# A change to a kernel

A Trainium2 kernel in Tile for eight cores. Each change is traced through the code before it is run; then its result is given, and at the end why.

## The inputs

From the reference program:

~~~python
kernel_name = 'mk_conv_preact_d2_conv_nchw32_a29c12'
~~~

The reference program's inputs, by name, type and shape, before any split over the cores:

~~~text
x: bfloat16 [16, 32, 256, 256]
L0_conv_w_c1: bfloat16 [8, 32]
L0_conv_w_c2: bfloat16 [128, 8]
L0_conv_weight1: bfloat16 [4, 32, 32, 3, 3]
L0_conv_weight2: bfloat16 [4, 32, 32, 3, 3]
L0_conv_weight3: bfloat16 [4, 32, 32, 3, 3]
L1_conv_weight: bfloat16 [32, 32, 64, 64]
L1_conv_bias: bfloat16 [32, 1, 1]
~~~

## The kernel

This version passes the check below.

~~~python
import numpy as np
from concourse import mybir, bass
from concourse.bass import RemoteDMATransfer, Dst
from concourse.libnrt import PhysicalAddress, get_dma_mask_from_physical, logical_to_physical_core_id
from concourse.kernels.custom_comms.mesh import tile_mesh_alltoall_device
BF = mybir.dt.bfloat16
F32 = mybir.dt.float32
ALU = mybir.AluOpType
ACTF = mybir.ActivationFunctionType
AX = mybir.AxisListType
GROUPS = [list(range(8))]
WP = 260
NI = 2
def input_shard_spec():
    return {"x": (("core_a", "core_b", "hbm"), None, None, None)}
def _tables():
    t = {}
    cm = np.arange(128) % 32
    p2 = np.arange(128) % 32
    t["a1"] = np.concatenate(
        [(p2[:, None] // 2 == cm[None, :] // 2) / 8.0, (p2[:, None] == cm[None, :]) / 4.0], 1)
    t["id128"] = np.eye(128)
    t["i4"] = (p2[:, None] == np.arange(32)[None, :]) * 1.0
    t["m4"] = (np.arange(128)[:, None] // 32 == np.arange(4)[None, :]) * 1.0
    k = np.arange(64)
    kh = (k // 8) * 8 + (k % 2) * 4 + (k % 8) // 2 + 96
    kw = np.arange(64) + 96
    h = np.arange(256)
    ah = 2 * np.pi * ((h[:, None] * kh[None, :]) % 256) / 256
    bw = 2 * np.pi * ((h[:, None] * kw[None, :]) % 256) / 256
    f1 = np.concatenate([np.cos(ah), np.sin(ah)], 1)
    t["f1"] = f1.reshape(128, 2, 128).reshape(128, 256)
    f2c = np.concatenate([np.cos(bw), np.sin(bw)], 1)
    f2s = np.concatenate([-np.sin(bw), np.cos(bw)], 1)
    f2 = np.stack([f2c, f2s], 1).reshape(2, 128, 2, 128)
    t["f2"] = f2.transpose(1, 0, 2, 3).reshape(128, 512)
    cb = np.stack([np.cos(bw) + np.sin(bw), np.cos(bw) - np.sin(bw)], 0)
    t["cb"] = cb.transpose(2, 0, 1).reshape(64, 512)
    g = np.stack([np.cos(ah), np.sin(ah)], 0).reshape(2, 128, 2, 64)
    t["gm"] = g.transpose(0, 3, 2, 1).reshape(128, 256)
    return {n: np.ascontiguousarray(a, dtype=np.float32) for n, a in t.items()}
def kernel(tc, ins, outs):
    nc = tc.nc
    x, out = ins["x"], outs[0]
    w5 = ins["L1_conv_weight"]
    V, S, G, T = nc.vector, nc.scalar, nc.gpsimd, nc.tensor
    pid = nc.sync.partition_id()
    with tc.tile_pool(name="dram", bufs=1, space=bass.MemoryType.DRAM) as dp, \
         tc.tile_pool(name="sb", bufs=1) as sp, \
         tc.tile_pool(name="psc", bufs=3, space=bass.MemoryType.PSUM) as psc, \
         tc.tile_pool(name="psl", bufs=2, space=bass.MemoryType.PSUM) as psl:
        def conv_ps():
            return psc.tile([128, 4, 256], F32, name="cps", tag="cps")
        def l1_ps():
            return psl.tile([128, 512], F32, name="lps", tag="lps")
        raws = {}
        def load_chunk(i, q, engines):
            h = q // 2
            if q % 2 == 0:
                raws[i, h] = sp.tile([128, 32, WP], BF, name="raw", tag="big", bufs=4)
            t = raws[i, h]
            v = x[i].rearrange("c (m g) w -> g c m w", g=4)
            o = (q % 2) * 16
            for g in range(4):
                engines[g % len(engines)].dma_start(
                    out=t[32 * g:32 * g + 32, o:o + 16, 2:258], in_=v[g, :, q * 16:q * 16 + 16, :])
        for q in range(4):
            load_chunk(0, q, [nc.sync])
        dum = sp.tile([128, 2], F32, name="dum")
        V.memset(dum[:], 1.0)
        S.activation(dum[:, 1:2], dum[:, 0:1], ACTF.Sqrt)
        tab = {n: nc.inline_tensor(a, name="tab_" + n) for n, a in _tables().items()}
        def const(n, dt, shape):
            t = sp.tile(shape, dt, name="c_" + n)
            G.dma_start(t[:], tab[n][:])
            return t
        a1 = const("a1", F32, [128, 256])
        wc1b = sp.tile([32, 8], BF, name="wc1b")
        G.dma_start(out=wc1b[:], in_=ins["L0_conv_w_c1"].rearrange("k c -> c k"))
        wc2b = sp.tile([8, 4, 32], BF, name="wc2b")
        wc2v = ins["L0_conv_w_c2"].rearrange("(o e) k -> k e o", e=4)
        for e in range(4):
            G.dma_start(out=wc2b[:, e, :], in_=wc2v[:, e, :])
        m4 = const("m4", F32, [128, 4])
        i4 = const("i4", BF, [128, 32])
        wnat = []
        for ci, nm in enumerate(("L0_conv_weight1", "L0_conv_weight2", "L0_conv_weight3")):
            t = sp.tile([128, 288], BF, name=f"wnat{ci}")
            nc.sync.dma_start(out=t[:], in_=ins[nm].rearrange("e o c a b -> (e o) (c a b)"))
            wnat.append(t)
        biasb = sp.tile([128, 1], BF, name="biasb")
        for g in range(4):
            nc.sync.dma_start(out=biasb[32 * g:32 * g + 32, :], in_=ins["L1_conv_bias"].rearrange("o a b -> o (a b)"))
        Z = sp.tile([128, 260], BF, name="Z")
        V.memset(Z[:], 0.0)
        def ring(n, r):
            t = sp.tile([128, r, WP], BF, name=n)
            if n != "xB":
                G.memset(t[:, :, 0:2], 0.0)
                G.memset(t[:, :, 258:260], 0.0)
            return t
        xB, g1, d1, g2, d2 = ring("xB", 8), ring("g1", 12), ring("d1", 12), ring("g2", 8), ring("d2", 12)
        Wc = [sp.tile([128, 3, 3, 2, 32], BF, name=f"Wc{i}") for i in range(NI)]
        for i in range(NI):
            G.memset(Wc[i][:], 0.0)
        f1 = const("f1", BF, [128, 256])
        f2 = const("f2", BF, [128, 512])
        id128 = const("id128", BF, [128, 128])
        cb = const("cb", BF, [64, 512])
        gm = const("gm", BF, [128, 256])
        ND, NA = 20, 4
        bnst = [sp.tile([128, 32, 6], F32, name=f"bnst{i}") for i in range(NI)]
        acc = [sp.tile([128, 2, 4], F32, name=f"acc{i}") for i in range(NI)]
        def stats_dve(i, q, k):
            t, o = raws[i, q // 2], (q % 2) * 16
            V.bn_stats(bnst[i][:, q * 5 + k, :], t[:, o + 2 * k:o + 2 * k + 2, 2:258])
        def stats_act(i, q):
            t, o = raws[i, q // 2], (q % 2) * 16
            src = t[:, o + 10:o + 16, 2:258]
            j1 = sp.tile([128, 6, 256], BF, name="junk", tag="recv1")
            S.activation(j1[:], src, ACTF.Copy, accum_out=acc[i][:, 0, q:q + 1])
            S.activation(j1[:], src, ACTF.Square, accum_out=acc[i][:, 1, q:q + 1])
        gns, cbias = [], []
        def rsqrt(a):
            V.tensor_scalar(a, a, 1e-5, None, ALU.add)
            S.activation(a, a, ACTF.Sqrt)
            S.activation(dum[:, 1:2], dum[:, 0:1], ACTF.Exp)
            V.reciprocal(a, a)
        def weights(i):
            mv = sp.tile([128, 2], F32, name=f"mv{i}")
            V.bn_aggr(mv[:], bnst[i][:, 0:ND, :])
            s2 = sp.tile([128, 2], F32, name=f"s2_{i}")
            sa = sp.tile([128, 2], F32, name=f"sa_{i}")
            V.reduce_sum(sa[:], acc[i][:], axis=AX.X)
            V.tensor_tensor(s2[:, 1:2], mv[:, 0:1], mv[:, 0:1], ALU.mult)
            V.tensor_tensor(s2[:, 1:2], s2[:, 1:2], mv[:, 1:2], ALU.add)
            V.tensor_copy(s2[:, 0:1], mv[:, 0:1])
            V.tensor_scalar(s2[:], s2[:], 40.0 / 64.0, None, ALU.mult)
            V.scalar_tensor_tensor(s2[:], sa[:], 1.0 / 16384.0, s2[:], ALU.mult, ALU.add)
            ps = l1_ps()
            T.matmul(ps[:, 0:2], a1[:, 0:128], s2[:], start=True, stop=True)
            T.matmul(ps[:, 2:3], a1[:, 128:256], s2[:, 0:1], start=True, stop=True)
            yield
            gs = sp.tile([128, 3], F32, name=f"gs{i}")
            V.tensor_copy(gs[:], ps[:, 0:3])
            gn = sp.tile([128, 2], F32, name=f"gn{i}")
            gap = sp.tile([128, 1], F32, name=f"gap{i}")
            V.tensor_copy(gn[:, 0:1], gs[:, 0:1])
            V.tensor_tensor(gn[:, 1:2], gs[:, 0:1], gs[:, 0:1], ALU.mult)
            V.tensor_tensor(gn[:, 1:2], gs[:, 1:2], gn[:, 1:2], ALU.subtract)
            rsqrt(gn[:, 1:2])
            V.tensor_scalar(gap[:], gs[:, 2:3], gn[:, 0:1], gn[:, 1:2], ALU.subtract, ALU.mult)
            gns.append(gn)
            ps2 = l1_ps()
            T.matmul(ps2[0:8, 0:1], wc1[:], gap[0:32, :], start=True, stop=True)
            yield
            hT = sp.tile([8, 1], F32, name=f"hT{i}")
            V.tensor_scalar(hT[:], ps2[0:8, 0:1], 0.0, None, ALU.max)
            ps3 = l1_ps()
            for g in range(4):
                for e in range(4):
                    T.matmul(ps3[32 * g:32 * g + 32, e:e + 1], wc2[:, e], hT[:], start=True, stop=True)
            yield
            mx = sp.tile([128, 1], F32, name=f"mx{i}")
            V.reduce_max(mx[:], ps3[:, 0:4], axis=AX.X)
            lg = sp.tile([128, 4], F32, name=f"lg{i}")
            V.tensor_scalar(lg[:], ps3[:, 0:4], mx[:], None, ALU.subtract)
            ex = sp.tile([128, 4], F32, name=f"ex{i}")
            sm = sp.tile([128, 1], F32, name=f"sm{i}")
            S.activation(ex[:], lg[:], ACTF.Exp, scale=1.0 / 30.0)
            for h in range(2):
                zv = Z[:, 0:64].rearrange("p (j w) -> p j w", w=2)
                V.tensor_scalar(raws[i, h][:, :, 0:2], zv, gn[:, 0:1], None, ALU.add)
                V.tensor_scalar(raws[i, h][:, :, 258:260], zv, gn[:, 0:1], None, ALU.add)
            V.reduce_sum(sm[:], ex[:], axis=AX.X)
            V.reciprocal(sm[:], sm[:])
            V.tensor_tensor(ex[:], ex[:], m4[:], ALU.mult)
            cf = sp.tile([128, 1], F32, name=f"cf{i}")
            V.reduce_sum(cf[:], ex[:], axis=AX.X)
            V.tensor_tensor(cf[:], cf[:], sm[:], ALU.mult)
            D = sp.tile([128, 32], BF, name=f"D{i}")
            V.tensor_scalar(D[:], i4[:], cf[:], None, ALU.mult)
            mb = sp.tile([128, 2], BF, name=f"mb{i}")
            V.tensor_copy(mb[:, 0:1], gn[:, 0:1])
            V.tensor_tensor(mb[:, 1:2], gn[:, 0:1], mb[:, 0:1], ALU.subtract)
            yield
            pw = conv_ps()
            for ci in range(3):
                wv = wnat[ci][:].rearrange("p (c k) -> p c k", k=9)
                for r in range(2):
                    for ky in range(3):
                        g = ky + r
                        for kx in range(3):
                            o = (kx * 2 + r) * 32
                            T.matmul(pw[32 * g:32 * g + 32, ci, o:o + 32], wv[:, :, ky * 3 + kx], D[:],
                                     start=True, stop=True)
            pv = pw[:, 0:3, 0:192].rearrange("p i (k r o) -> p i k r o", k=3, r=2)
            for pr, r in ((slice(0, 96), 0), (slice(32, 64), 1), (slice(64, 128), 1)):
                V.tensor_scalar(Wc[i][pr, 0, :, r, :], pv[pr, 0, :, r, :], gn[pr, 1:2], None, ALU.mult)
            for ci in (1, 2):
                for pr, r in ((slice(0, 96), 0), (slice(32, 64), 1), (slice(64, 128), 1)):
                    S.copy(Wc[i][pr, ci, :, r, :], pv[pr, ci, :, r, :])
            yield
            pb = l1_ps()
            for half in range(2):
                for dx in range(3):
                    T.matmul(pb[64 * half:64 * half + 64, 0:2], Wc[i][:, 0, dx].rearrange("p r o -> p (r o)"), mb[:],
                             start=(dx == 0), stop=(dx == 2))
            yield
            cbi = sp.tile([128, 1], F32, name=f"cbi{i}")
            V.reduce_sum(cbi[:], pb[:, 0:2], axis=AX.X)
            V.tensor_scalar(cbi[:], cbi[:], -1.0, None, ALU.mult)
            cbias.append(cbi)
        def first_stats():
            for q in range(4):
                for k in range(5):
                    stats_dve(0, q, k)
                stats_act(0, q)
        bias = sp.tile([128, 1], F32, name="bias")
        V.tensor_copy(bias[:], biasb[:])
        wc1 = sp.tile([32, 8], F32, name="wc1")
        V.tensor_copy(wc1[:], wc1b[:])
        wc2 = sp.tile([8, 4, 32], F32, name="wc2")
        V.tensor_copy(wc2[:], wc2b[:])
        nbias = sp.tile([128, 1], F32, name="nbias")
        V.tensor_scalar(nbias[:], bias[:], -1.0, None, ALU.mult)
        W2 = sp.tile([128, 4, 64, 64], BF, name="W2")
        G.memset(W2[:], 0.0)
        def build_w2(hf):
            wn = sp.tile([128, 2, 32, 64], BF, name="wn", tag="av")
            for s2 in range(2):
                for s in (2 * hf, 2 * hf + 1):
                    nc.sync.dma_start(out=wn[32 * s2:32 * s2 + 32, s % 2],
                                      in_=w5[:, :, bass.ds(pid * 8 + (4 * s2 + s), 1), :].rearrange("c o x y -> c o (x y)"))
                    if s2 or s:
                        row = 64 - pid * 8 - (4 * s2 + s)
                    else:
                        row = ((8 - pid) % 8) * 8
                    nc.sync.dma_start(out=wn[64 + 32 * s2:96 + 32 * s2, s % 2],
                                      in_=w5[:, :, bass.ds(row, 1), :].rearrange("c o x y -> c o (x y)"))
            for s2 in range(2):
                for s in (2 * hf, 2 * hf + 1):
                    G.tensor_copy(W2[32 * s2:32 * s2 + 32, s, :, 32 * s2:32 * s2 + 32],
                                  wn[32 * s2:32 * s2 + 32, s % 2].rearrange("c o y -> c y o"))
                    pr = slice(64 + 32 * s2, 96 + 32 * s2)
                    sv = wn[pr, s % 2].rearrange("c o y -> c y o")
                    G.tensor_copy(W2[pr, s, 0:1, 32 * s2:32 * s2 + 32], sv[:, 0:1, :])
                    G.tensor_copy(W2[pr, s, 1:64, 32 * s2:32 * s2 + 32], sv[:, 63:0:-1, :])
        def segs(j0, j1, *mods):
            j = j0
            while j < j1:
                n = min([j1 - j] + [m - (j + off) % m for off, m in mods])
                yield j, n
                j += n
        def load_res(i, v):
            xr = sp.tile([128, 8, 256], BF, name="xr", tag="xr", bufs=3)
            vr = x[i][:, 1:253, :].rearrange("c (m g) w -> g c m w", g=4)
            lo, hi = max(8 * v, 1), min(8 * v + 8, 64)
            if hi > lo:
                for g in range(4):
                    nc.sync.dma_start(out=xr[32 * g:32 * g + 32, lo - 8 * v:hi - 8 * v, :],
                                      in_=vr[g, :, lo - 1:hi - 1, :])
            if v == 0:
                nc.sync.dma_start(out=xr[96:128, 0, :], in_=x[i, :, 0, :])
            if v == 8:
                for g in range(3):
                    nc.sync.dma_start(out=xr[32 * g:32 * g + 32, 0, :], in_=x[i, :, 253 + g, :])
            return xr
        def make_xb(i, u):
            lo, hi = max(4 * u, 1), min(4 * u + 4, 65)
            for j, n in segs(lo, hi, (-1, 32)):
                S.copy(xB[0:64, j % 8:j % 8 + n, :], raws[i, (j - 1) // 32][64:128, (j - 1) % 32:(j - 1) % 32 + n, :])
            lo, hi = 4 * u, min(4 * u + 4, 64)
            if hi > lo:
                V.tensor_copy(xB[64:128, lo % 8:lo % 8 + hi - lo, :], raws[i, lo // 32][0:64, lo % 32:lo % 32 + hi - lo, :])
            mean = gns[i][:, 0:1]
            if u == 0:
                V.tensor_scalar(xB[0:64, 0, :], Z[0:64, :], mean[0:64], None, ALU.add)
            if u == 16:
                V.tensor_scalar(xB[64:128, 0, :], Z[64:128, :], mean[64:128], None, ALU.add)
        def mms(i, ci, u, A, B, bmax):
            ps = conv_ps()
            for b in range(2):
                j0 = 4 * u + 2 * b
                if j0 > 64:
                    break
                hi = min(j0 + 2, 65)
                ha, hb = A(max(j0, 1), hi), B(j0, min(hi, bmax + 1))
                for k in range(max(len(ha), len(hb))):
                    for dx in range(3):
                        w = Wc[i][:, ci, dx].rearrange("p r o -> p (r o)")
                        for half, hs in ((0, ha), (1, hb)):
                            if k < len(hs):
                                j, n, t, o = hs[k]
                                T.matmul(ps[64 * half:64 * half + 64, j - 4 * u:j - 4 * u + n, :], w,
                                         t[:, o:o + n, 1 + dx:257 + dx], start=(dx == 0), stop=(dx == 2))
            return ps
        def src_ring(t, r):
            return lambda a, b: [(j, n, t, j % r) for j, n in segs(a, b, (0, r))]
        def src_raw(i):
            return lambda a, b: [(j, n, raws[i, (j - 1) // 32], (j - 1) % 32) for j, n in segs(a, b, (-1, 32))]
        def conv1(i, u):
            ps = mms(i, 0, u, src_raw(i), src_ring(xB, 8), 64)
            cbi = cbias[i]
            def ev(pr, j, n):
                S.activation(g1[pr, j % 12:j % 12 + n, 2:258], ps[pr, j - 4 * u:j - 4 * u + n, :], ACTF.Identity,
                             bias=cbi[pr, :])
            if u == 0:
                ev(slice(0, 128), 1, 3)
                ev(slice(96, 128), 0, 1)
                V.memset(g1[64:96, 0, 2:258], 0.0)
            elif u < 16:
                ev(slice(0, 128), 4 * u, 4)
            else:
                ev(slice(0, 96), 64, 1)
                V.memset(g1[96:128, 64 % 12, 2:258], 0.0)
            if u < 16:
                o = 4 * u % 12
                V.tensor_copy(d1[0:64, o:o + 4, :], g1[64:128, o:o + 4, :])
            for j, n in segs(max(4 * u, 1), min(4 * u + 4, 65), (0, 12), (-1, 12)):
                V.tensor_copy(d1[64:128, (j - 1) % 12:(j - 1) % 12 + n, :], g1[0:64, j % 12:j % 12 + n, :])
        def conv2(i, u):
            ps = mms(i, 1, u, src_ring(g1, 12), src_ring(d1, 12), 63)
            if u == 0:
                S.copy(g2[:, 1:4, 2:258], ps[:, 1:4, :])
                S.copy(g2[64:128, 0, 2:258], ps[64:128, 0, :])
                V.memset(g2[0:64, 0, 2:258], 0.0)
            elif u < 16:
                o = 4 * u % 8
                S.copy(g2[:, o:o + 4, 2:258], ps[:])
            else:
                S.copy(g2[0:64, 0, 2:258], ps[0:64, 0, :])
                V.memset(g2[64:128, 0, 2:258], 0.0)
            for j, n in segs(max(4 * u, 1), min(4 * u + 4, 65), (0, 8), (0, 12)):
                V.tensor_copy(d2[64:128, j % 12:j % 12 + n, :], g2[0:64, j % 8:j % 8 + n, :])
            if u < 16:
                for j, n in segs(4 * u, 4 * u + 4, (0, 8), (1, 12)):
                    V.tensor_copy(d2[0:64, (j + 1) % 12:(j + 1) % 12 + n, :], g2[64:128, j % 8:j % 8 + n, :])
        x1d = [dp.tile([32, 65, 4, 256], BF, name=f"x1d{i}", addr_space="Local") for i in range(NI)]
        st2 = [sp.tile([128, 2, 18], F32, name=f"st2_{i}") for i in range(NI)]
        for i in range(NI):
            G.memset(st2[i][:], 0.0)
        def conv3(i, u, xr):
            ps = mms(i, 2, u, src_ring(d2, 12), src_ring(g2, 8), 64)
            dv = x1d[i][:].rearrange("c j g w -> g c j w")
            o = 4 * (u % 2)
            def add(pr, s, col):
                t = xr[pr, s.start + o:s.stop + o, :]
                V.scalar_tensor_tensor(t, ps[pr, s, :], bias[pr, :], t, ALU.add, ALU.add,
                                       accum_out=st2[i][pr, 0, col:col + 1])
                jk = sp.tile([128, 4, 256], BF, name="jk", tag="jk")
                S.activation(jk[pr, s, :], t, ACTF.Square, bias=nbias[pr, :], accum_out=st2[i][pr, 1, col:col + 1])
            if u == 0:
                add(slice(0, 128), slice(1, 4), 0)
                add(slice(96, 128), slice(0, 1), 17)
            elif u < 16:
                add(slice(0, 128), slice(0, 4), u)
            else:
                add(slice(0, 96), slice(0, 1), 16)
            if u == 1:
                for g in range(4):
                    nc.sync.dma_start(out=dv[g, :, 1:8, :], in_=xr[32 * g:32 * g + 32, 1:8, :])
                nc.sync.dma_start(out=dv[3, :, 0, :], in_=xr[96:128, 0, :])
            elif u == 16:
                for g in range(3):
                    nc.sync.dma_start(out=dv[g, :, 64, :], in_=xr[32 * g:32 * g + 32, 0, :])
            elif u % 2 == 1:
                v = u // 2
                for g in range(4):
                    nc.sync.dma_start(out=dv[g, :, 8 * v:8 * v + 8, :], in_=xr[32 * g:32 * g + 32, :, :])
        x1T = {}
        def load_x1t(i, hc, e):
            if e == 0:
                x1T[i, hc] = sp.tile([128, 16, 2, 256], BF, name="x1T", tag="big", bufs=4)
            src = x1d[i][:].rearrange("c j g w -> c (j g) w")[:, 3:259, :].rearrange("c (p t) w -> p c t w", t=2)
            nc.sync.dma_start(out=x1T[i, hc][16 * e:16 * e + 16], in_=src[16 * e:16 * e + 16, 16 * hc:16 * hc + 16])
        xrs = {}
        def conv_all(hook, piece):
            for t in range(17 + 17 + 3):
                for i in range(NI):
                    s = t - 17 * i
                    if not 0 <= s < 20:
                        continue
                    if s == 0:
                        make_xb(i, 0)
                    if s < 17:
                        conv1(i, s)
                        if s + 1 < 17:
                            make_xb(i, s + 1)
                        piece()
                    if 0 <= s - 2 < 17:
                        conv2(i, s - 2)
                        piece()
                    if 0 <= s - 3 < 17:
                        conv3(i, s - 3, xrs[i, (s - 3) // 2])
                        piece()
                    if s % 2 == 1 and s // 2 <= 8:
                        xrs[i, s // 2] = load_res(i, s // 2)
                    done = (s - 4) // 2 if s < 19 else 8
                    was = (s - 5) // 2
                    for hc, first in ((0, 12), (1, 17)):
                        if s >= first:
                            for e in range(0 if s == first else was, done):
                                load_x1t(i, hc, e)
                hook(t)
        r2s = {}
        def gn2(i):
            s2 = sp.tile([128, 2], F32, name=f"s22_{i}")
            V.reduce_sum(s2[:], st2[i][:], axis=AX.X)
            V.tensor_scalar(s2[:], s2[:], 1.0 / 16384.0, None, ALU.mult)
            V.tensor_tensor(s2[:, 0:1], s2[:, 0:1], bias[:], ALU.subtract)
            ps = l1_ps()
            T.matmul(ps[:, 0:2], a1[:, 0:128], s2[:], start=True, stop=True)
            yield
            gs = sp.tile([128, 2], F32, name=f"gs2{i}")
            V.tensor_copy(gs[:], ps[:, 0:2])
            r2 = sp.tile([128, 1], F32, name=f"r2{i}")
            V.tensor_tensor(r2[:], gs[:, 0:1], gs[:, 0:1], ALU.mult)
            V.tensor_tensor(r2[:], gs[:, 1:2], r2[:], ALU.subtract)
            rsqrt(r2[:])
            V.tensor_scalar(r2[:], r2[:], 1.0 / 65536.0, None, ALU.mult)
            r2s[i] = r2
        AT, spec, recv1, mixed, recv2, Tp, Vt = ({} for _ in range(7))
        def st1(i, c0):
            if c0 == 0:
                AT[i] = sp.tile([128, 2, 128, 32], BF, name="AT", tag="av")
            xt = x1T[i, c0 // 16]
            ps = l1_ps()
            pv = ps[:].rearrange("p (a c k) -> p a c k", a=2, c=2)
            for wt in range(2):
                for c in range(2):
                    for t in range(2):
                        T.matmul(pv[:, wt, c, :], xt[:, c0 % 16 + c, t, wt * 128:wt * 128 + 128],
                                 f1[:, t * 128:t * 128 + 128], start=(t == 0), stop=(t == 1))
            o = AT[i][:, :, :, c0:c0 + 2]
            iv = pv.rearrange("p a c k -> p a k c")
            if c0 % 4 == 0:
                S.copy(o, iv)
            else:
                V.tensor_copy(o, iv)
        f2v = f2[:].rearrange("p (a b f) -> p a b f", a=2, b=2)
        def st2p(i, q0):
            if q0 == 0:
                spec[i] = sp.tile([128, 8, 256], BF, name="spec", tag="spec")
            ps = l1_ps()
            for q in range(8):
                for e in range(2):
                    n = 0
                    for wt in range(2):
                        for cs in range(2):
                            k0 = cs * 64 + 2 * (q0 + q)
                            T.matmul(ps[64 * e:64 * e + 64, q * 64:q * 64 + 64],
                                     AT[i][:, wt, k0:k0 + 2, :].rearrange("p s c -> p (s c)"),
                                     f2v[:, wt, cs, 64 * e:64 * e + 64], start=(n == 0), stop=(n == 3))
                            n += 1
            o = spec[i][:, q0 // 4:q0 // 4 + 2, :].rearrange("p a f -> p (a f)")
            S.activation(o, ps[:], ACTF.Copy, scale=r2s[i][:])
        def a2a1(i):
            recv1[i] = sp.tile([128, 8, 256], BF, name="recv1", tag="recv1")
            tile_mesh_alltoall_device(tc, recv1[i][:], spec[i][:], replica_groups=GROUPS)
        def mix(i, spl):
            if spl == 0:
                mixed[i] = sp.tile([128, 8, 128], BF, name="mixed", tag="mixed")
            ps = l1_ps()
            pv = ps[:].rearrange("p (k b) -> p k b", k=64)
            for sph in range(2):
                s = spl * 2 + sph
                for kw in range(64):
                    T.matmul(pv[64 * sph:64 * sph + 64, kw, :], W2[:, s, kw, :],
                             recv1[i][:, :, s * 64 + kw], start=True, stop=True)
            V.tensor_copy(mixed[i][:, :, spl * 64:spl * 64 + 64].rearrange("p r f -> p f r"), pv)
        def a2a2(i):
            recv2[i] = sp.tile([128, 8, 128], BF, name="recv2", tag="recv2")
            tile_mesh_alltoall_device(tc, recv2[i][:], mixed[i][:], replica_groups=GROUPS)
        def tpose(i, r0):
            if r0 == 0:
                Tp[i] = sp.tile([64, 64, 32], BF, name="Tp", tag="spec")
            ps = l1_ps()
            for r in range(2):
                for spl in range(2):
                    n = (r * 2 + spl) * 128
                    T.matmul(ps[0:64, n:n + 128], recv2[i][:, r0 + r, spl * 64:spl * 64 + 64], id128[:],
                             start=True, stop=True)
            S.copy(Tp[i][:, r0 * 8:r0 * 8 + 16, :].rearrange("p k o -> p (k o)"), ps[0:64, :])
        def inv_a(i, o0):
            if o0 == 0:
                Vt[i] = sp.tile([128, 32, 256], BF, name="Vt", tag="av")
            ps = l1_ps()
            for o in range(2):
                for v in range(2):
                    T.matmul(ps[64 * v:64 * v + 64, o * 256:o * 256 + 256], Tp[i][:, :, o0 + o],
                             cb[:, v * 256:v * 256 + 256], start=True, stop=True)
            S.copy(Vt[i][:, o0:o0 + 2, :].rearrange("p o w -> p (o w)"), ps[:])
        def inv_b(i, o0, t):
            xt = x1T[i, o0 // 16]
            ps = l1_ps()
            T.matmul(ps[:], gm[:, t * 128:t * 128 + 128],
                     Vt[i][:, o0:o0 + 2, :].rearrange("p o w -> p (o w)"), start=True, stop=True)
            xv = xt[:, o0 % 16:o0 % 16 + 2, t, :]
            V.tensor_tensor(xv, ps[:].rearrange("p (o w) -> p o w", o=2), xv, ALU.add)
        NS = 4
        rbuf = sp.tile([128, NS, 7, 512], BF, name="rbuf")
        oall = out.rearrange("(r i) c (p t) w -> i c p r (t w)", i=NI, t=2)
        oown = out.rearrange("(r i) c (p t) w -> r i p c (t w)", i=NI, t=2)
        def gather(i, c_lo, c_hi):
            def xch(c):
                return x1T[i, c // 16][:, c % 16].rearrange("p t w -> p (t w)")
            with tc.collective(replica_groups=GROUPS, shared_outs=[rbuf[:]], sems=2 * NS, alternate_barrier_sems=True) as cc:
                for arm in tc.SwitchCoreId([mybir.EngineType.Pool], n=128):
                    r = arm.logical % 8
                    phys = [logical_to_physical_core_id(arm.logical - r + s, arm.node_id_4) for s in range(8)]
                    pas = [PhysicalAddress.from_phys(p, node_id=arm.node_id_4) for p in phys]
                    if r == 0:
                        masks = [get_dma_mask_from_physical(arm.pa.phys, p) for p in phys]
                        tot = sum(bin(get_dma_mask_from_physical(p, arm.pa.phys)).count("1") for p in phys[1:])
                        free = 0xffff
                        eng = {}
                        for s in sorted(range(1, 8), key=lambda s: bin(masks[s]).count("1")):
                            e = masks[s] & free
                            eng[s] = e & -e
                            free &= ~eng[s]
                        cc.wait_entry_barrier(synchronizes=[rbuf[:]])
                        def credit(c):
                            k = c % NS
                            sem = cc.sems[NS + k]
                            cc.remote_sem_update(sem, pid=pas[1].pnc, routing_id=pas[1].rid, dma_engine_mask=eng[1],
                                                 release=[rbuf[:, k]])
                            cc.remote_dma_fused([RemoteDMATransfer(
                                dma_engine_mask=eng[s],
                                dst=Dst(rid=pas[s].rid, pnc=pas[s].pnc, write_sem=sem.sem)) for s in range(2, 8)])
                        for c in range(c_lo, c_hi):
                            k = c % NS
                            if c % 4 == 0:
                                nc.gpsimd.dma_start(out=oown[0, i][:, c:c + 4, :],
                                                    in_=x1T[i, c // 16][:, c % 16:c % 16 + 4].rearrange("p c t w -> p c (t w)"))
                            cc.wait_inc(cc.sems[k], tot, acquire=[rbuf[:, k]])
                            nc.gpsimd.dma_start(out=oall[i, c][:, 1:8, :], in_=rbuf[:, k])
                            if c - 1 >= c_lo and c - 1 + NS < c_hi:
                                credit(c - 1)
                    else:
                        mask = get_dma_mask_from_physical(arm.pa.phys, phys[0])
                        for c in range(c_lo, c_hi):
                            k = c % NS
                            if c - NS >= c_lo:
                                cc.wait_inc(cc.sems[NS + k], 1, block_collective=True)
                            cc.remote_dma(rbuf[:, k, r - 1, :], xch(c), remote_sem=cc.sems[k],
                                          pid=pas[0].pnc, routing_id=pas[0].rid, dma_engine_mask=mask)
        def schedule():
            first_stats()
            for _ in weights(0):
                pass
            slots = [[] for _ in range(111)]
            def put(k, f):
                slots[k].append(f)
            w1 = weights(1)
            for n in range(7):
                put(34 + 2 * n, lambda: next(w1, None))
            g2n = gn2(0)
            at = 63
            put(at - 2, lambda: next(g2n, None))
            put(at, lambda: next(g2n, None))
            for n in range(16):
                put(at + n // 4, lambda n=n: st1(0, 2 * n))
            at += 4
            for n in range(4):
                put(at + n // 2, lambda n=n: st2p(0, 8 * n))
            at += 2
            put(at, lambda: a2a1(0))
            at += 4
            for n in range(2):
                put(at + n, lambda n=n: mix(0, n))
            put(at + 1, lambda: a2a2(0))
            at += 6
            for n in range(4):
                put(at + n // 2, lambda n=n: tpose(0, 2 * n))
            at += 2
            for n in range(17):
                if n < 16:
                    put(at + n // 2, lambda n=n: inv_a(0, 2 * n))
                if n:
                    for t in range(2):
                        put(at + n // 2, lambda n=n, t=t: inv_b(0, 2 * n - 2, t))
            put(at + 9, lambda: gather(0, 0, 26))
            turn = iter(slots)
            def piece():
                for f in next(turn):
                    f()
            def hook(t):
                if t in (0, 2, 4, 6):
                    load_chunk(1, t // 2, [nc.sync])
                if t in (1, 8):
                    build_w2(t // 8)
                if 3 <= t <= 10:
                    q, k = (t - 3) // 2, (t - 3) % 2
                    for n in ((0, 1, 2) if k == 0 else (3, 4)):
                        stats_dve(1, q, n)
                    if k:
                        stats_act(1, q)
            conv_all(hook, piece)
            g2n = gn2(1)
            next(g2n, None)
            for n in range(16):
                st1(1, 2 * n)
                if n == 2:
                    next(g2n, None)
            for n in range(4):
                st2p(1, 8 * n)
            a2a1(1)
            gather(0, 26, 29)
            mix(1, 0)
            mix(1, 1)
            a2a2(1)
            gather(0, 29, 32)
            for n in range(4):
                tpose(1, 2 * n)
            for n in range(17):
                if n < 16:
                    inv_a(1, 2 * n)
                if n:
                    inv_b(1, 2 * n - 2, 0)
                    inv_b(1, 2 * n - 2, 1)
            gather(1, 0, 32)
        ET = mybir.EngineType
        with tc.manual_schedule(engines={ET.PE, ET.DVE, ET.Activation, ET.SP}):
            schedule()
~~~

## The check

Each version is built for the chip and then run in the instruction-level simulator with its race detector on. The run must end, and the outputs must be finite and agree with the reference within bounds. A version can fail by a data race, a semaphore race, a deadlock, NaN or inf, wrong values, a read of memory that it has not written, or a refusal by the build. The simulator fills memory that was never written with NaN and refuses most reads of bytes that still belong to an earlier tile. Tile gives a tile its slot at its first write; tiles of one tag take their slots in the order in which the code first writes them, while other ready work may be reordered; a deadlock over slots is found when the kernel is built.

## Change 1, to the kernel above

~~~diff
--- before.py
+++ after.py
@@ -113,7 +113,7 @@
         acc = [sp.tile([128, 2, 4], F32, name=f"acc{i}") for i in range(NI)]
         def stats_dve(i, q, k):
             t, o = raws[i, q // 2], (q % 2) * 16
-            V.bn_stats(bnst[i][:, q * 5 + k, :], t[:, o + 2 * k:o + 2 * k + 2, 2:258])
+            V.bn_stats(bnst[i][:, q * (5, 8)[i] + k, :], t[:, o + 2 * k:o + 2 * k + 2, 2:258])
         def stats_act(i, q):
             t, o = raws[i, q // 2], (q % 2) * 16
             src = t[:, o + 10:o + 16, 2:258]
@@ -128,15 +128,17 @@
             V.reciprocal(a, a)
         def weights(i):
             mv = sp.tile([128, 2], F32, name=f"mv{i}")
-            V.bn_aggr(mv[:], bnst[i][:, 0:ND, :])
+            V.bn_aggr(mv[:], bnst[i][:, 0:(ND, 32)[i], :])
             s2 = sp.tile([128, 2], F32, name=f"s2_{i}")
             sa = sp.tile([128, 2], F32, name=f"sa_{i}")
-            V.reduce_sum(sa[:], acc[i][:], axis=AX.X)
+            if i == 0:
+                V.reduce_sum(sa[:], acc[i][:], axis=AX.X)
             V.tensor_tensor(s2[:, 1:2], mv[:, 0:1], mv[:, 0:1], ALU.mult)
             V.tensor_tensor(s2[:, 1:2], s2[:, 1:2], mv[:, 1:2], ALU.add)
             V.tensor_copy(s2[:, 0:1], mv[:, 0:1])
-            V.tensor_scalar(s2[:], s2[:], 40.0 / 64.0, None, ALU.mult)
-            V.scalar_tensor_tensor(s2[:], sa[:], 1.0 / 16384.0, s2[:], ALU.mult, ALU.add)
+            if i == 0:
+                V.tensor_scalar(s2[:], s2[:], 40.0 / 64.0, None, ALU.mult)
+                V.scalar_tensor_tensor(s2[:], sa[:], 1.0 / 16384.0, s2[:], ALU.mult, ALU.add)
             ps = l1_ps()
             T.matmul(ps[:, 0:2], a1[:, 0:128], s2[:], start=True, stop=True)
             T.matmul(ps[:, 2:3], a1[:, 128:256], s2[:, 0:1], start=True, stop=True)
@@ -340,6 +342,12 @@
         st2 = [sp.tile([128, 2, 18], F32, name=f"st2_{i}") for i in range(NI)]
         for i in range(NI):
             G.memset(st2[i][:], 0.0)
+        late = []
+        def squares():
+            while late:
+                i, pr, s, t, col = late.pop(0)
+                jk = sp.tile([128, 4, 256], BF, name="jk", tag="jk")
+                S.activation(jk[pr, s, :], t, ACTF.Square, bias=nbias[pr, :], accum_out=st2[i][pr, 1, col:col + 1])
         def conv3(i, u, xr):
             ps = mms(i, 2, u, src_ring(d2, 12), src_ring(g2, 8), 64)
             dv = x1d[i][:].rearrange("c j g w -> g c j w")
@@ -348,8 +356,7 @@
                 t = xr[pr, s.start + o:s.stop + o, :]
                 V.scalar_tensor_tensor(t, ps[pr, s, :], bias[pr, :], t, ALU.add, ALU.add,
                                        accum_out=st2[i][pr, 0, col:col + 1])
-                jk = sp.tile([128, 4, 256], BF, name="jk", tag="jk")
-                S.activation(jk[pr, s, :], t, ACTF.Square, bias=nbias[pr, :], accum_out=st2[i][pr, 1, col:col + 1])
+                late.append((i, pr, s, t, col))
             if u == 0:
                 add(slice(0, 128), slice(1, 4), 0)
                 add(slice(96, 128), slice(0, 1), 17)
@@ -385,14 +392,16 @@
                         make_xb(i, 0)
                     if s < 17:
                         conv1(i, s)
-                        if s + 1 < 17:
-                            make_xb(i, s + 1)
                         piece()
                     if 0 <= s - 2 < 17:
                         conv2(i, s - 2)
                         piece()
+                    squares()
                     if 0 <= s - 3 < 17:
                         conv3(i, s - 3, xrs[i, (s - 3) // 2])
+                    if s + 1 < 17:
+                        make_xb(i, s + 1)
+                    if 0 <= s - 3 < 17:
                         piece()
                     if s % 2 == 1 and s // 2 <= 8:
                         xrs[i, s // 2] = load_res(i, s // 2)
@@ -590,13 +599,11 @@
                     load_chunk(1, t // 2, [nc.sync])
                 if t in (1, 8):
                     build_w2(t // 8)
-                if 3 <= t <= 10:
-                    q, k = (t - 3) // 2, (t - 3) % 2
-                    for n in ((0, 1, 2) if k == 0 else (3, 4)):
-                        stats_dve(1, q, n)
-                    if k:
-                        stats_act(1, q)
+                if 3 <= t <= 13:
+                    for n in range(3 * (t - 3), min(3 * (t - 2), 32)):
+                        stats_dve(1, n // 8, n % 8)
             conv_all(hook, piece)
+            squares()
             g2n = gn2(1)
             next(g2n, None)
             for n in range(16):
~~~

### Trace

1. The hunks, in order.
 - `stats_dve`: the column becomes `q * (5, 8)[i] + k`. Image 1 therefore uses all 32 columns of `bnst[1]` ([128, 32, 6] F32).
 - `weights`: `bn_aggr` reads `0:(ND, 32)[i]`, which is 20 columns for image 0 and 32 for image 1. The uses of `sa` and `acc` and the 40/64 scaling become image 0 only.
 - `late` and `squares()`: the Square activations into `jk` and `st2[i][:, 1, col]` are queued instead of issued inside `add`.
 - `conv3.add`: it appends (i, pr, s, t, col), with `t` a view of an `xr` tile (tag "xr", bufs 3).
 - `conv_all`: `make_xb(i, s + 1)` moves behind `conv3`, `squares()` comes before `conv3`, and the third `piece()` follows `make_xb`.
 - `hook`: image 1 statistics run for t = 3..13, three per trip, all through `stats_dve`. `stats_act(1, q)` is gone.
 - After `conv_all`, one `squares()` is added.

2. Image 1 shape and formula. For n in 0..31, `stats_dve(1, n // 8, n % 8)` writes column (n // 8) * 8 + n % 8 = n. It reads rows o + 2k to o + 2k + 1 with k up to 7, which is rows 14 and 15 of a 16-row chunk and stays within the 32 rows of `raws`. Thirty-two equal groups of 512 elements give mean and variance over all 16384, so dropping the 40/64 scale is right. `acc[1]` is no longer written, and its only reader, `V.reduce_sum(sa[:], acc[i][:], axis=AX.X)`, is guarded by `if i == 0`. The arithmetic agrees.

3. Do the image 1 chunks arrive in program order before their statistics? `load_chunk(1, t // 2, ...)` runs at t = 0, 2, 4, 6 for q = 0..3. Statistics for q = 0 start at t = 3, q = 1 (n = 8) at t = 5, q = 2 (n = 16) at t = 8 and q = 3 (n = 24) at t = 11. Each chunk's load is traced before its reader, so Tile draws the wait.

4. When are the last columns written? `for n in range(3 * (t - 3), min(3 * (t - 2), 32))` gives:
 - t = 3: n = 0, 1, 2.
 - t = 8: n = 15, 16, 17.
 - t = 12: n = 27, 28, 29.
 - t = 13: n = 30, 31.
 `hook(t)` stands outside the `for i` loop, so it runs at the end of trip t, after all of that trip's pieces.

5. When does `weights(1)` start? `put(34 + 2 * n, lambda: next(w1, None))` puts the first `next` in slot 34. Slots are consumed one per `piece()`:
 - t = 0: one piece (conv1), slot 0.
 - t = 1: one piece (s - 2 = -1, so conv1 only), slot 1.
 - t = 2: conv1 and conv2, slots 2 and 3.
 - t = 3: conv1, conv2 and conv3, slots 4, 5, 6.
 - From t = 3 to t = 16, three each, so trip t starts at slot 4 + 3(t - 3).
 - t = 13: 4 + 30 = 34.
 Moving `make_xb` does not change this count: the third `piece()` is still gated by `0 <= s - 3 < 17`. Slot 34 is the piece just after `conv1(0, 13)`, the first in trip 13.

6. Does `bn_aggr` at slot 34 see all 32 columns? The first `next(w1)` executes `V.bn_aggr(mv[:], bnst[i][:, 0:(ND, 32)[i], :])` with 0:32. At that point hooks up to t = 12 have run, so columns 0..29 are written. Columns 30 and 31 are written by hook(13), after slots 34, 35 and 36.
 Both the reader and the writers are VectorE instructions, and `tc.manual_schedule` lists `ET.DVE`, so the code order stands. Tile takes the later writes as write-after-read and makes them follow.

7. Could those columns hold something valid already? `bnst` is created as `sp.tile([128, 32, 6], F32, name=f"bnst{i}")`. It has no memset, unlike `st2` and `Wc`, and `stats_dve` is its only writer. The tile has its own name and one buffer, and it already has a slot from n = 0. So 2 × 6 fp32 = 48 bytes per partition are read with nothing written there. In the version before the change, columns 0..19 were complete at hook(10), three trips ahead of slot 34; the longer range removed that margin. The simulator has NaN in those bytes. Mean and variance become NaN, then `s2`, `gs`, `gn` and, through `gn`, `Wc[1]`.

8. Deferred squares: can an `xr` slot be reused too early or lock up? Tile v is loaded at s = 2v + 1 and used by `conv3` at s = 2v + 3 and 2v + 4. Its last square is issued at s = 2v + 5, and the slot is next written by v + 3 at s = 2v + 7. Across images: image 0's v = 6 has its last square at t = 17 and image 1's v = 0 loads at t = 18. For v = 7 it is t = 19 against t = 20; v = 8 has its square at t = 19, inside image 1's s = 2 trip, against t = 22. Every release is issued before its taker.

9. Does `gn2(0)` see all its squares? Slot 61 falls at t = 22 (t = 20 holds 55..57, t = 21 holds 58..60), and image 0's last square is at t = 19. Image 1's remaining squares are issued by the added call before `gn2(1)`. `late` stores `i`, so the accumulator columns are right.

10. Does the moved `make_xb` still precede its reader? `make_xb(i, s + 1)` follows `conv1(i, s)` and precedes `conv1(i, s + 1)` in the next trip. Image 1's pad columns are written at slot 40 (t = 15), before `make_xb(1, 0)` at t = 17. This part holds.

11. Weighing. The deferral, the ring and the slot reuse hold. The one fault is certain on every schedule: `bn_aggr` for image 1 is issued in trip 13 before hook(13) writes columns 30 and 31. The unwritten read comes first and the NaN is its consequence, so the forecast is a failure as a read of memory never written, with NaN in an output as the next likely name for it.

Verdict before the run: it reads memory that it has not written, or goes out of bounds (chance of passing: 3 in 100).

### Result

The version read memory that it had not written, or went out of bounds.

~~~text
concourse.bass_interp.WorkerFailure: Worker process crashed during simulation: 1 (exit code 1), 2 (exit code 1), 3 (exit code 1), 4 (exit code 1), 5 (exit code 1), 6 (exit code 1), 7 (exit code 1), 8 (exit code 1)
Worker 1 raised RuntimeError: Attempt to read data for sbuf tensor bnst1_182 (id: 32) accessed memory that's partially uninitialized
(The other workers' errors are in this exception's `raised`, and on stderr.)
~~~

## Trying a fix

Step 7, with steps 4 to 6, found this fault: `bnst1_182` is `bnst[1]`, whose columns 30 and 31 `hook(13)` writes after slot 34's `bn_aggr`. A repair must finish them by `hook(12)`; delaying `weights(1)` instead would push `cbias` past `conv1(1, 0)`.

~~~diff
--- before.py
+++ after.py
@@ -600,6 +600,6 @@
                 if t in (1, 8):
                     build_w2(t // 8)
-                if 3 <= t <= 13:
-                    for n in range(3 * (t - 3), min(3 * (t - 2), 32)):
+                if 2 <= t <= 12:
+                    for n in range(3 * (t - 2), min(3 * (t - 1), 32)):
                         stats_dve(1, n // 8, n % 8)
             conv_all(hook, piece)
~~~

Trips 2 to 12 now write all 32 columns, the last two in `hook(12)`, before slot 34 in trip 13. The chunks start to be read at t = 2, 4, 7 and 10, after their loads at 0, 2, 4 and 6. No tile grows. The remaining risk is a second fault in the deferred squares or the unused `acc[1]`, which the first one hid; steps 8 to 10 and the completed build weigh against it. Chance of passing: 94 in 100.

The patched version passed the check.

The run confirms that ending the statistics in `hook(12)` cures the fault; the patched version was not run on a chip. It keeps three groups per trip and the whole change, and adds no ordering. The clause before the patch, "would push `cbias` past `conv1(1, 0)`", holds only if the spacing of two slots is kept: the seven steps of `weights(1)` also fit in slots 37 to 46, another place to mend.

## Why change 1 failed

The rule is that bytes must be written before they are read; it comes from the check's text. In a hand-scheduled order, every write whose bytes a reader takes must be issued before that reader; here the hook runs after its trip's pieces, so writes made in a hook for a reader in a piece must end in a hook of a trip before the reader's. Before the change the narrower read, `0:ND`, protected these lines, since `hook(10)` had completed it. By the code a chip would be harmed (not run): `bn_aggr` would take whatever lay in the unwritten bytes as statistics.

The trace in hindsight. The forecast was right, and steps 4 to 7 decided it. One number in step 8 is false: the last square of image 0's `v = 7` is issued in trip 18, not 19, because `conv3(0, 15)` queues it there and the `squares()` call of image 1's s = 1 pass in the same trip issues it; the slot is still released before t = 20, so the step's conclusion stands. Its general counts for tile v also fail for `v = 8`, which `conv3` uses only at s = 19; the step gives image 0's `v = 8` its own correct trips, and nothing takes the slot of image 1's. The NaN that step 7 expects further on was not seen, since the simulator stopped at the read. The failure did not settle steps 8 to 10; the patched version keeps the deferred squares and the moved `make_xb`, and its passing run supports them.

To carry over. When a change stretches a hand-scheduled producer loop over more trips, or widens its consumer's range, recount the slot in which the consumer is issued against the last trip that writes, including whether the hook runs before or after that trip's pieces.
